# GNN message-passing kernel: narrower aggregation bands, weight and edge-offset loads moved to other stages, index loads issued one segment earlier, and a count stage cut to the live window width

A Trainium2 kernel in raw Bass, reviewed for correctness before it was run.

## The reference

~~~python
import numpy as np
import jax
import jax.numpy as jnp
def _softmax(x, axis=-1):
    return jax.nn.softmax(x, axis=axis)
def _gelu(x):
    return jax.nn.gelu(x, approximate=True)
def _silu(x):
    return jax.nn.silu(x)
def _sigmoid(x):
    return jax.nn.sigmoid(x)
def _layernorm(x, axis=-1, eps=1e-05):
    m = jnp.mean(x, axis=axis, keepdims=True)
    v = jnp.var(x, axis=axis, keepdims=True)
    return (x - m) / jnp.sqrt(v + eps)
def _scatter_add(tgt, idx, src, axis=0):
    return tgt.at[idx].add(src)
def _segment_sum(src, seg, n):
    return jax.ops.segment_sum(src, seg, n)
kernel_name = 'mk_gnn_preln_d1_gnn_r8_9f6caf'
def setup_inputs(seed: int=0):
    np.random.seed(seed)
    _w = jnp.asarray
    def _rec_inputs():
        import jax
        import jax.numpy as jnp
        _gk = jax.random.key(seed)
        x = -0.0005121 + 1.001 * jax.random.normal(jax.random.fold_in(_gk, 1), (6250, 64), jnp.float32)
        src = jax.random.randint(jax.random.fold_in(_gk, 2), (200000,), 0, 6250, jnp.int32)
        dst = jnp.minimum((6250 * jax.random.uniform(jax.random.fold_in(_gk, 3), (200000,)) ** 2.0).astype(jnp.int32), 49999)
        _o = jnp.argsort(dst, stable=True)
        src = src[_o]
        dst = dst[_o]
        edge_attr_16 = 0.000714719 + 1.00021 * jax.random.normal(jax.random.fold_in(_gk, 11), (200000, 16), jnp.float32)
        return (x, src, dst, edge_attr_16)
    x, src, dst, edge_attr_16 = _rec_inputs()
    def _L0_gnn_setup():
        import jax, jax.numpy as jnp
        import numpy as np
        N_NODES = 6250
        N_EDGES = 25000
        NODE_F = 64
        EDGE_F = 16
        HID = 32
        LAT = 16
        def _glorot(key, shape):
            fan_in, fan_out = (shape[0], shape[1])
            lim = np.sqrt(6.0 / (fan_in + fan_out))
            return jax.random.uniform(key, shape, jnp.float32, -lim, lim)
        def _nnconv(x, src, dst, edge_attr, w1, b1, w2, b2, root_w, root_b):
            h = jax.nn.relu(edge_attr @ w1 + b1)
            w_e = (h @ w2 + b2).reshape(-1, HID, HID)
            msg = jnp.einsum('eh,eho->eo', x[src], w_e)
            agg = jax.ops.segment_sum(msg, dst, num_segments=N_NODES)
            cnt = jax.ops.segment_sum(jnp.ones((msg.shape[0], 1), x.dtype), dst, num_segments=N_NODES)
            agg = agg / jnp.maximum(cnt, 1.0)
            return agg + x @ root_w + root_b
        key = jax.random.key(seed)
        ks = jax.random.split(key, 24)
        inp = {'x': jax.random.normal(ks[0], (N_NODES, NODE_F), jnp.float32), 'edge_index': jax.random.randint(ks[1], (2, N_EDGES), 0, N_NODES, jnp.int64), 'edge_attr': jax.random.normal(ks[2], (N_EDGES, EDGE_F), jnp.float32), 'lin_in_w': _glorot(ks[3], (NODE_F, HID)), 'lin_in_b': jnp.zeros((HID,), jnp.float32), 'edge_w1': jnp.stack([_glorot(ks[4 + i], (EDGE_F, HID)) for i in range(3)]), 'edge_b1': jnp.zeros((3, HID), jnp.float32), 'edge_w2': jnp.stack([_glorot(ks[7 + i], (HID, HID * HID)) * 0.1 for i in range(3)]), 'edge_b2': jnp.zeros((3, HID * HID), jnp.float32), 'root_w': jnp.stack([_glorot(ks[10 + i], (HID, HID)) for i in range(3)]), 'root_b': jnp.zeros((3, HID), jnp.float32), 'lin_out_w': _glorot(ks[13], (HID, LAT)), 'lin_out_b': jnp.zeros((LAT,), jnp.float32), 'dec_w1': _glorot(ks[14], (LAT, HID)), 'dec_b1': jnp.zeros((HID,), jnp.float32), 'dec_w2': _glorot(ks[15], (HID, NODE_F)), 'dec_b2': jnp.zeros((NODE_F,), jnp.float32)}
        return inp
    _L0_gnn_all = _L0_gnn_setup()
    _L0_gnn_in = {k: v for k, v in _L0_gnn_all.items() if k in ('lin_in_w', 'lin_in_b', 'edge_w1', 'edge_b1', 'edge_w2', 'edge_b2', 'root_w', 'root_b', 'lin_out_w', 'lin_out_b', 'dec_w1', 'dec_b1', 'dec_w2', 'dec_b2')}
    del _L0_gnn_all
    return {'x': x, 'src': src, 'dst': dst, 'edge_attr_16': edge_attr_16, 'L0_gnn_lin_in_w': _L0_gnn_in['lin_in_w'], 'L0_gnn_lin_in_b': _L0_gnn_in['lin_in_b'], 'L0_gnn_edge_w1': _L0_gnn_in['edge_w1'], 'L0_gnn_edge_b1': _L0_gnn_in['edge_b1'], 'L0_gnn_edge_w2': _L0_gnn_in['edge_w2'], 'L0_gnn_edge_b2': _L0_gnn_in['edge_b2'], 'L0_gnn_root_w': _L0_gnn_in['root_w'], 'L0_gnn_root_b': _L0_gnn_in['root_b'], 'L0_gnn_lin_out_w': _L0_gnn_in['lin_out_w'], 'L0_gnn_lin_out_b': _L0_gnn_in['lin_out_b'], 'L0_gnn_dec_w1': _L0_gnn_in['dec_w1'], 'L0_gnn_dec_b1': _L0_gnn_in['dec_b1'], 'L0_gnn_dec_w2': _L0_gnn_in['dec_w2'], 'L0_gnn_dec_b2': _L0_gnn_in['dec_b2']}
def reference(x, src, dst, edge_attr_16, L0_gnn_lin_in_w, L0_gnn_lin_in_b, L0_gnn_edge_w1, L0_gnn_edge_b1, L0_gnn_edge_w2, L0_gnn_edge_b2, L0_gnn_root_w, L0_gnn_root_b, L0_gnn_lin_out_w, L0_gnn_lin_out_b, L0_gnn_dec_w1, L0_gnn_dec_b1, L0_gnn_dec_w2, L0_gnn_dec_b2):
    import jax
    import jax.numpy as jnp
    def _L0_gnn_ref(x, edge_index, edge_attr, lin_in_w, lin_in_b, edge_w1, edge_b1, edge_w2, edge_b2, root_w, root_b, lin_out_w, lin_out_b, dec_w1, dec_b1, dec_w2, dec_b2):
        import jax, jax.numpy as jnp
        import numpy as np
        N_NODES = 6250
        N_EDGES = 25000
        NODE_F = 64
        EDGE_F = 16
        HID = 32
        LAT = 16
        def _glorot(key, shape):
            fan_in, fan_out = (shape[0], shape[1])
            lim = np.sqrt(6.0 / (fan_in + fan_out))
            return jax.random.uniform(key, shape, jnp.float32, -lim, lim)
        def _nnconv(x, src, dst, edge_attr, w1, b1, w2, b2, root_w, root_b):
            h = jax.nn.relu(edge_attr @ w1 + b1)
            w_e = (h @ w2 + b2).reshape(-1, HID, HID)
            msg = jnp.einsum('eh,eho->eo', x[src], w_e)
            agg = jax.ops.segment_sum(msg, dst, num_segments=N_NODES)
            cnt = jax.ops.segment_sum(jnp.ones((msg.shape[0], 1), x.dtype), dst, num_segments=N_NODES)
            agg = agg / jnp.maximum(cnt, 1.0)
            return agg + x @ root_w + root_b
        src, dst = (edge_index[0], edge_index[1])
        h = jax.nn.relu(x @ lin_in_w + lin_in_b)
        for i in range(3):
            h = _nnconv(h, src, dst, edge_attr, edge_w1[i], edge_b1[i], edge_w2[i], edge_b2[i], root_w[i], root_b[i])
            h = jax.nn.relu(h)
        z = h @ lin_out_w + lin_out_b
        d = jax.nn.relu(z @ dec_w1 + dec_b1)
        return d @ dec_w2 + dec_b2
    edge_index = jnp.stack([src, dst])
    h = jnp.maximum(_layernorm(x, axis=-1), 0.0)
    x = x + _L0_gnn_ref(h, edge_index, edge_attr_16, L0_gnn_lin_in_w, L0_gnn_lin_in_b, L0_gnn_edge_w1, L0_gnn_edge_b1, L0_gnn_edge_w2, L0_gnn_edge_b2, L0_gnn_root_w, L0_gnn_root_b, L0_gnn_lin_out_w, L0_gnn_lin_out_b, L0_gnn_dec_w1, L0_gnn_dec_b1, L0_gnn_dec_w2, L0_gnn_dec_b2)
    return x
_drawn_inputs = setup_inputs
def setup_inputs(seed=0):
    import zlib
    import numpy as np
    out = dict(_drawn_inputs(seed))
    spreads = {'L0_gnn_lin_in_b': (0.0, 0.598),
     'L0_gnn_edge_b1': (0.0, 2.0),
     'L0_gnn_edge_b2': (0.0, 0.1),
     'L0_gnn_root_b': (0.0, 0.8),
     'L0_gnn_lin_out_b': (0.0, 2.0),
     'L0_gnn_dec_b1': (0.0, 0.8),
     'L0_gnn_dec_b2': (0.0, 0.8)}
    factors = {'edge_attr_16': 8.0, 'L0_gnn_edge_w1': 8.0, 'L0_gnn_edge_w2': 5.675}
    for name, (base, spread) in spreads.items():
        noise = np.random.default_rng([zlib.crc32(name.encode()), seed]).standard_normal(out[name].shape)
        drawn = base * np.exp(spread * noise) if base else spread * noise
        out[name] = jnp.asarray(drawn.astype(out[name].dtype))
    for name, factor in factors.items():
        out[name] = (out[name] * factor).astype(out[name].dtype)
    return out
~~~

## The kernel before

This version passed the check below.

Parts that the change does not touch are left out, as marked.

~~~python
from contextlib import ExitStack
import concourse.bass as bass
from concourse import mybir
F32 = mybir.dt.float32
BF16 = mybir.dt.bfloat16
I32 = mybir.dt.int32
U32 = mybir.dt.uint32
ALU = mybir.AluOpType
ACT = mybir.ActivationFunctionType
AX = mybir.AxisListType
P = 128
N_NODES = 6250
N_EDGES = 200000
NODE_F = 64
EDGE_F = 16
HID = 32
LAT = 16
LAYERS = 3
EPS = 1e-5
JN = P // HID
GROUPS = -(-N_NODES // JN)
ROWS = -(-GROUPS // P)
GPAD = ROWS * P
GBANK = -(-GROUPS // 4)
GBANKS = [(b * GBANK, min(GBANK, GROUPS - b * GBANK)) for b in range(4)]
BAND = 512
BANDS = -(-GROUPS // BAND)
SUB = 6
SUBS = 3
SEG = SUB * SUBS
SEGS = 3
CHUNK = SEG * SEGS
CHUNKS = -(-N_EDGES // (P * CHUNK))
TILES = CHUNKS * CHUNK
TROWS = -(-TILES // P)
TPAD = TROWS * P
RING = 3
GRING = SEGS * SUBS
HE_SEGS = CHUNKS * SEGS + 2
WINDOWS = [(0, 11, 4), (11, 20, 3), (20, CHUNKS, 2)]
NGMAX = 4
WMAX = JN * NGMAX
K1 = HID + 1
PARTS = 3
PW = HID // 2
ROW_W = PARTS * PW
FAR = 1 << 20
LCM = 12
PRODUCTS = [(0, 2), (0, 1), (0, 0), (1, 1), (1, 0), (2, 0)]
def groups_of_tile(t):
    c = min(t // CHUNK, CHUNKS - 1)
    return next(ng for a, b, ng in WINDOWS if a <= c < b)
def groups_of_block(c):
    return max(groups_of_tile(t) for t in range(c * P, min((c + 1) * P, TILES)))
def gnn_program(nc, x_rows, src_t, dst_t, ea_t, w1_b, w2_b, root_b, root_bias, lin_w, lin_bias,
                lout_b, lout_bias, dec1_b, dec1_bias, dec2_b, dec2_bias, tile_ng, tile_valid,
                tile_scale, out):
    table = nc.dram_tensor("node_table", (GPAD * JN, ROW_W), U32, kind="Internal").ap()
    local_dram = nc.dram_tensor("local_of_edge", (P, TPAD), F32, kind="Internal").ap()
    table_rows = table.rearrange("(c p j) w -> p c (j w)", p=P, j=JN)
    with ExitStack() as ctx:
        def sb(name, shape, dt=F32):
            return ctx.enter_context(nc.sbuf_tensor(name, shape, dt))
        sem_list = []
        def sem(name):
            s = ctx.enter_context(nc.semaphore(name))
            sem_list.append(s)
            return s
        ps = ctx.enter_context(nc.psum_tensor("ps", [P, 8, 512], F32))
# ... lines 70 to 95 left out
        XM_W = PARTS * SUB * WMAX * PW
# ... lines 97 to 100 left out
        XW = ROWS * JN * NODE_F
# ... lines 102 to 105 left out
        LT_W = TROWS * P
# ... lines 107 to 114 left out
        cnt_b = mk_flat[:, 3200:3200 + RING * WMAX * HID // 2].bitcast(BF16).rearrange("p (d w) -> p d w", d=RING)
        he_ps = ps[:, 6:8, :].rearrange("p b c -> p (b c)").rearrange("p (a c) -> p a c", a=4)[:, 0:SUBS, :]
        contr = ps[:, 7, 256:512]
        r_parts = work[:, 0:RING * PARTS * 256].bitcast(BF16).rearrange("p (d a w) -> p d a w", d=RING, a=PARTS)
        r_rest = work[:, RING * PARTS * 256:RING * PARTS * 256 + RING * 512].rearrange("p (d w) -> p d w", d=RING)
        small = sb("small", [P, 8, ROWS * JN])
        ones = sb("ones", [P, 2], BF16)
        prew = sb("prew", [P, 2, P])
        biases = sb("biases", [P, 4])
        weights_in = ctx.enter_context(nc.semaphore("weights_in"))
        s_load = sem("s_load")
        s_w = sem("s_w")
        s_dve = sem("s_dve")
        s_act = sem("s_act")
        s_pe = sem("s_pe")
        s_pool = sem("s_pool")
        s_store = sem("s_store")
        idx_in = [sem(f"idx_in{i}") for i in range(RING)]
        ea_in = [sem(f"ea_in{i}") for i in range(RING)]
# ... lines 134 to 153 left out
        with nc.Block() as block:
            @block.sync
            def _(sp):
                sp.dma_start(dst_i, dst_t).then_inc(s_load, 16)
                sp.dma_start(ngt[:, :], tile_ng).then_inc(s_load, 16)
                sp.dma_start(small[:, 7, 0:TROWS], tile_scale).then_inc(s_load, 16)
                sp.dma_start(valid, tile_valid).then_inc(s_load, 16)
                sp.dma_start(prew[:, :, :], lin_w).then_inc(s_w, 16)
                sp.dma_start(biases[:, 0:1], lin_bias).then_inc(s_w, 16)
                sp.dma_start(x_in.rearrange("p (c w) -> p c w", c=ROWS), x_rows).then_inc(s_w, 16)
                sp.wait_ge(s_act, TROWS)
                sp.dma_start(local_dram, local[:, :]).then_inc(s_store, 16)
                sp.wait_ge(s_store, 16)
            @block.gpsimd
            def _(pool):
                nc.gpsimd.memset(ident[:, :], 0.0).then_inc(s_pool, 1)
                nc.gpsimd.iota(iota_i, pattern=[[1, NGMAX - 1 + BAND]], base=-(NGMAX - 1),
                               channel_multiplier=0).then_inc(s_pool, 1)
                pool.wait_ge(s_pool, 2)
                nc.gpsimd.affine_select(out=ident[:, :], in_=ident[:, :], compare_op=ALU.not_equal, fill=1.0,
                                        base=0, pattern=[[-1, P]], channel_multiplier=1).then_inc(s_pool, 1)
                pool.wait_ge(s_pool, 3)
                nc.gpsimd.memset(msg_t[:, :, :], 0.0)
                nc.gpsimd.memset(agg[:, :], 0.0)
# ... lines 178 to 271 left out
            def _(pe):
# ... lines 273 to 279 left out
                for a in range(2):
                    for c in range(ROWS):
# ... lines 282 to 284 left out
                        nc.tensor.transpose(ps[:, 4 + n % 4, 0:P],
                                            x_c[:, (2 * c + a) * P:(2 * c + a + 1) * P],
                                            ident[:, :]).then_inc(s_pe, 1)
                pe.wait_ge(s_act, TROWS + 1 + 2 * ROWS)
                pe.wait_ge(s_w, 48)
                for b in range(4):
                    w = GPAD // 4
# ... lines 292 to 296 left out
            def _(act):
                for c in range(TROWS):
                    act.wait_ge(s_pe, c + 1)
                    nc.scalar.copy(local[:, c * P:(c + 1) * P], ps[:, c % 4, 0:P]).then_inc(s_act, 1)
                act.wait_ge(s_dve, 12)
                nc.scalar.activation(small[:, 4, :], small[:, 3, :], ACT.Sqrt).then_inc(s_act, 1)
                for n in range(2 * ROWS):
                    act.wait_ge(s_pe, TROWS + n + 1)
                    nc.scalar.copy(x_t[:, n // ROWS, (n % ROWS) * P:(n % ROWS + 1) * P],
                                   ps[:, 4 + n % 4, 0:P]).then_inc(s_act, 1)
                act.wait_ge(s_w, 48)
                for b in range(4):
                    w = GPAD // 4
                    act.wait_ge(s_pe, TROWS + 2 * ROWS + b + 1)
                    nc.scalar.activation(node_h[:, b * w:(b + 1) * w], ps[:, b, 0:w], ACT.Relu,
                                         bias=biases[:, 0:1]).then_inc(s_act, 1)
        stage_end()
        need = nc.values_load(counts_i[0:1, 2 * TROWS:2 * TROWS + 1], min_val=1, max_val=LCM * GROUPS)
# ... lines 315 to 332 left out
                nc.vector.tensor_scalar(local[:, first * CHUNK:end * CHUNK], local[:, first * CHUNK:end * CHUNK],
                                        float(-JN * ng), None, ALU.add)
        with nc.Fori(0, n_passes) as _p:
            with nc.Block() as block:
                @block.vector
                def _(dve):
                    for c in range(TROWS):
                        if c >= 3:
                            dve.wait_ge(s_pe, c - 2)
                        nc.vector.tensor_tensor(into[:, c % 3, :, :],
                                                local[:, c * P:(c + 1) * P].unsqueeze(2).to_broadcast([P, P, WMAX]),
                                                iota_w[:, :].unsqueeze(1).to_broadcast([P, P, WMAX]),
                                                ALU.is_equal).then_inc(s_dve, 1)
                    nc.vector.tensor_copy(g0_band[:, :], g0[:, :])
                    nc.vector.drain()
                    next_windows()
                    dve.wait_ge(s_pe, TROWS)
                    nc.vector.tensor_tensor(cnt.rearrange("p c w -> p (c w)"), ps[:, 0, 0:TROWS * WMAX],
                                            valid, ALU.mult)
                @block.tensor
                def _(pe):
                    for c in range(TROWS):
                        pe.wait_ge(s_dve, c + 1)
                        for w in range(WMAX):
                            last = nc.tensor.matmul(ps[:, 0, c * WMAX + w:c * WMAX + w + 1], into[:, c % 3, :, w],
                                                    ones[:, 0:1], start=True, stop=True)
                        last.then_inc(s_pe, 1)
            stage_end()
            with nc.Fori(0, n_bands) as band:
                with nc.Block() as block:
                    @block.scalar
                    def _(act):
                        for c in range(TROWS):
                            if c >= RING:
                                act.wait_ge(s_pe, c - RING + 1)
                            nc.scalar.copy(cnt_b[:, c % RING, :].rearrange("p (w o) -> p w o", o=HID),
                                           cnt[:, c, :].unsqueeze(2).to_broadcast([P, WMAX, HID])).then_inc(s_act, 1)
                    @block.vector
                    def _(dve):
                        for c in range(TROWS):
                            if c >= RING:
                                dve.wait_ge(s_pe, c - RING + 1)
                            tile_onehot(c).then_inc(s_dve, 1)
                            if c:
                                dve.wait_ge(s_pe, c)
                                if c >= 2:
                                    dve.wait_ge(s_store, c - 1)
                                add_band(dve, c - 1, band).then_inc(s_store, 1)
                        dve.wait_ge(s_pe, TROWS)
                        dve.wait_ge(s_store, TROWS - 1)
                        add_band(dve, TROWS - 1, band)
                        nc.vector.tensor_scalar(g0_band[:, :], g0_band[:, :], float(-BAND), None, ALU.add)
                    @block.tensor
                    def _(pe):
                        for c in range(TROWS):
                            pe.wait_ge(s_dve, c + 1)
                            pe.wait_ge(s_act, c + 1)
                            if c >= 2:
                                pe.wait_ge(s_store, c - 1)
                            band_products([(g, cnt_b[:, c % RING, g * P:(g + 1) * P])
                                           for g in range(groups_of_block(c))], c).then_inc(s_pe, 1)
                stage_end()
        with nc.Block() as block:
            @block.vector
            def _(dve):
                nc.vector.tensor_scalar(recip[:, :], agg[:, 0:GROUPS], 1.0, None, ALU.max)
                nc.vector.drain()
                nc.vector.reciprocal(recip[:, :], recip[:, :])
        stage_end()
        with nc.Fori(0, LAYERS) as layer:
            h_r = work[:, 0:16 * P].rearrange("p (q w) -> p q w", q=4)
            tab = mk_flat[:, 0:ROWS * JN * ROW_W]
            tab_b = tab.bitcast(BF16).rearrange("p (c j s h) -> p c j s h", c=ROWS, j=JN, s=PARTS)
            quads = [(q * 4, min(4, ROWS - q * 4)) for q in range(-(-ROWS // 4))]
            with nc.Block() as block:
                @block.sync
                def _(sp):
                    for q, (c0, cn) in enumerate(quads):
                        sp.wait_ge(s_dve, 2 * q + 3)
                        sp.dma_start(table_rows[:, c0:c0 + cn, :],
                                     tab.bitcast(U32).rearrange("p (c w) -> p c w", c=ROWS)[:, c0:c0 + cn, :]
                                     ).then_inc(s_store, 16)
                    sp.dma_start(w2[:, :, :].rearrange("p k o -> p (k o)"),
                                 w2_b[bass.ds(layer, 1)].rearrange("a p w -> (a p) w")).then_inc(weights_in, 16)
                    sp.dma_start(w1[:, :], w1_b[bass.ds(layer, 1)].rearrange("a p w -> (a p) w")).then_inc(weights_in, 16)
                    sp.dma_start(rootw[:, :],
                                 root_b[bass.ds(layer, 1)].rearrange("a p w -> (a p) w")).then_inc(weights_in, 16)
                    sp.dma_start(rootbias[:, :],
                                 root_bias[bass.ds(layer, 1)].rearrange("a p w -> (a p) w")).then_inc(weights_in, 16)
                    sp.dma_start(local[:, :], local_dram).then_inc(weights_in, 16)
                    sp.wait_ge(s_store, 16 * len(quads))
                @block.tensor
                def _(pe):
                    for c in range(ROWS):
                        last = nc.tensor.transpose(ps[:, c // 4, (c % 4) * P:(c % 4 + 1) * P],
                                                   node_h[:, c * P:(c + 1) * P], ident[:, :])
                        if c % 4 == 3 or c == ROWS - 1:
                            last.then_inc(s_pe, 1)
                @block.scalar
                def _(act):
                    for q, (c0, cn) in enumerate(quads):
                        src = ps[:, q, 0:cn * P].rearrange("p (c j h) -> p c j h", c=cn, j=JN)
                        act.wait_ge(s_pe, q + 1)
                        nc.scalar.copy(tab_b[:, c0:c0 + cn, :, 0, :], src).then_inc(s_act, 1)
                        act.wait_ge(s_dve, 2 * q + 2)
                        rest = h_r[:, q, 0:cn * P].rearrange("p (c j h) -> p c j h", c=cn, j=JN)
                        nc.scalar.copy(tab_b[:, c0:c0 + cn, :, 1, :], rest).then_inc(s_act, 1)
                @block.gpsimd
                def _(pool):
                    nc.gpsimd.memset(agg[:, :], 0.0)
                @block.vector
                def _(dve):
                    nc.vector.tensor_copy(g0[:, :], g0_first[:, :]).then_inc(s_dve, 1)
                    for q, (c0, cn) in enumerate(quads):
                        src = ps[:, q, 0:cn * P].rearrange("p (c j h) -> p c j h", c=cn, j=JN)
                        rest = h_r[:, q, 0:cn * P].rearrange("p (c j h) -> p c j h", c=cn, j=JN)
                        dve.wait_ge(s_act, 2 * q + 1)
                        nc.vector.tensor_tensor(rest, src, tab_b[:, c0:c0 + cn, :, 0, :],
                                                ALU.subtract).then_inc(s_dve, 1)
                        dve.wait_ge(s_act, 2 * q + 2)
                        nc.vector.tensor_tensor(tab_b[:, c0:c0 + cn, :, 2, :], rest,
                                                tab_b[:, c0:c0 + cn, :, 1, :], ALU.subtract).then_inc(s_dve, 1)
            stage_end()
            with nc.Fori(0, n_passes) as _p:
                with nc.Block() as block:
                    @block.sync
                    def _(sp):
                        for n in range(2):
                            sp.dma_start(ea[0:SUB * EDGE_F, n, :, :].rearrange("p a e -> p (a e)"),
                                         ea_t[n]).then_inc(ea_in[n], 16)
                        with sp.Fori(0, CHUNKS) as i:
                            for s in range(SEGS):
                                sp.wait_ge(xm_done, i * (SEGS * SUBS) + (s * SUBS + 3))
                                sp.dma_start(idx[:, s, :],
                                             src_t[bass.ds(i * SEGS + s, 1)].rearrange("a p t -> (a p) t")
                                             ).then_inc(idx_in[s], 16)
                                sp.wait_ge(he_mm, i * SEGS + (s + 1))
                                sp.dma_start(ea[0:SUB * EDGE_F, (s + 2) % RING, :, :].rearrange("p a e -> p (a e)"),
                                             ea_t[bass.ds(i * SEGS + (s + 2), 1)].rearrange("a p w -> (a p) w")
                                             ).then_inc(ea_in[(s + 2) % RING], 16)
                    @block.gpsimd
                    def _(pool):
                        with pool.Fori(0, CHUNKS) as i:
                            for s in range(SEGS):
                                pool.wait_ge(idx_in[s], i * 16 + 16)
                                for q in range(SUBS):
                                    pool.wait_ge(xm_done, i * (SEGS * SUBS) + (s * SUBS + q + 1))
                                    nc.gpsimd.sem_inc(slot_taken, 1)
                                    for t in range(SUB):
                                        nc.gpsimd.indirect_dma_start(
                                            out=xg[:, s * SUBS + q, t, :], out_offset=None, in_=table,
                                            in_offset=bass.IndirectOffsetOnAxis(
                                                ap=idx[:, s, q * SUB + t:q * SUB + t + 1], axis=0),
                                        ).then_inc(gathered[s * SUBS + q], 16)
                        for n in range(GRING):
                            pool.wait_ge(gathered[n], CHUNKS * SUB * 16)
                    def he_rest(slot):
                        nc.vector.tensor_tensor(he_r[:, :, :], he32[:, slot, :, :], hp[:, slot, 0, :, 0:HID],
                                                ALU.subtract).then_inc(he_r1, 1)
                    def he_middle(slot):
                        nc.vector.tensor_copy(hp[:, slot, 1, :, 0:HID], he_r[:, :, :]).then_inc(he_mid, 1)
                    def he_low(slot):
                        nc.vector.tensor_tensor(hp[:, slot, 2, :, 0:HID], he_r[:, :, :],
                                                hp[:, slot, 1, :, 0:HID], ALU.subtract).then_inc(he_split, 1)
                    @block.vector
                    def _(dve):
                        nc.vector.sem_inc(xm_done, SEGS * SUBS)
                        dve.wait_ge(he_act, 1)
                        dve.wait_ge(weights_in, layer * 80 + 80)
                        he_rest(0)
                        dve.wait_ge(he_r1, 1)
                        he_middle(0)
                        dve.wait_ge(he_mid, 1)
                        he_low(0)
                        for first, end, ng in WINDOWS:
                            w = JN * ng
                            with dve.Fori(first, end) as i:
                                for s in range(SEGS):
# ... lines 511 to 516 left out
                                    nc.vector.tensor_scalar(mask[:, s, :, 0:w], eq[:, :, 0:w], -1, None,
                                                            ALU.mult).then_inc(mask_set, 1)
                                    dve.wait_ge(mask_set, i * SEGS + (s + 1))
                                    for q in range(SUBS):
                                        dve.wait_ge(gathered[s * SUBS + q], i * (SUB * 16) + SUB * 16)
                                        dve.wait_ge(units_done, i * (SEGS * SUBS) + (s * SUBS + q + 1))
                                        for a in range(PARTS):
                                            last = nc.vector.tensor_tensor(
# ... lines 525 to 529 left out
                                                ALU.bitwise_and)
                                        last.then_inc(xm_done, 1)
                                        if q == 0:
                                            dve.wait_ge(he_act, i * SEGS + (s + 2))
# ... lines 534 to 543 left out
                    def he_products(slot):
                        for a in range(SUBS):
                            last = nc.tensor.matmul(he_ps[:, a, 0:SUB * HID], ea[:, slot, a, :], w1[:, :],
                                                    start=True, stop=True)
                        last.then_inc(he_mm, 1)
                    @block.tensor
                    def _(pe):
                        nc.tensor.sem_inc(units_done, SUBS)
                        nc.tensor.sem_inc(he_mm, 1)
                        pe.wait_ge(weights_in, layer * 80 + 80)
                        for n in range(2):
                            pe.wait_ge(ea_in[n], 16)
                            if n:
                                pe.wait_ge(he_act, n)
                            he_products(n)
                        for first, end, ng in WINDOWS:
                            with pe.Fori(first, end) as i:
                                for s in range(SEGS):
                                    pe.wait_ge(ea_in[(s + 2) % RING], i * 16 + (16 if s == 0 else 32))
                                    pe.wait_ge(he_act, i * SEGS + (s + 2))
                                    if s == 0:
# ... lines 565 to 567 left out
                                    for q in range(SUBS):
                                        pe.wait_ge(xm_done, i * (SEGS * SUBS) + (s * SUBS + q + 10))
                                        pe.wait_ge(evac, i * (SEGS * SUBS) + (s * SUBS + q + 1))
                                        xb = xm[:, q, 0:PARTS * SUB * JN * ng * PW].bitcast(BF16).rearrange(
                                            "p (a u c) -> p a u c", a=PARTS, u=SUB * ng)
                                        for t in range(SUB):
                                            for g in range(ng):
                                                u = (t % 3) * ng + g
                                                for n, (a, b) in enumerate(PRODUCTS):
                                                    last = nc.tensor.matmul(
                                                        ps[:, 2 * q + t // 3, u * K1:(u + 1) * K1],
                                                        xb[:, a, t * ng + g, :], hp[:, s, b, q * SUB + t, :],
                                                        start=n == 0, stop=n == len(PRODUCTS) - 1)
                                        last.then_inc(units_done, 1)
                                pe.wait_ge(evac, i * (SEGS * SUBS) + (SEGS * SUBS + SUBS))
                                pe.wait_ge(he_act, i * SEGS + (SEGS + 2))
                                for k in range(K1):
                                    last = nc.tensor.matmul(contr[:, 0:CHUNK * ng], w2[:, k, :],
                                                            mk[:, k, 0:CHUNK * ng], start=k == 0, stop=k == K1 - 1)
                                last.then_inc(contr_done, 1)
                    def he_high(slot):
                        he = he_ps[:, :, 0:SUB * HID]
                        nc.scalar.activation(he32[:, slot, :, :].rearrange("p (a t) h -> p a (t h)", a=SUBS), he, ACT.Relu)
                        for a in range(SUBS):
                            last = nc.scalar.activation(hp[:, slot, 0, a * SUB:(a + 1) * SUB, 0:HID],
# ... lines 593 to 596 left out
                    def _(act):
# ... lines 598 to 602 left out
                        for first, end, ng in WINDOWS:
                            with act.Fori(first, end) as i:
                                for s in range(SEGS):
                                    for q in range(SUBS):
                                        n = s * SUBS + q
                                        if q == 0:
                                            act.wait_ge(he_mm, i * SEGS + (s + 4))
                                            act.wait_ge(units_done, i * (SEGS * SUBS) + (s * SUBS + 3))
                                            he_high((s + 2) % RING)
                                        act.wait_ge(units_done, i * (SEGS * SUBS) + (n + 4))
                                        nc.scalar.copy(
                                            mk[:, :, n * SUB * ng:(n + 1) * SUB * ng].rearrange(
# ... lines 615 to 622 left out
                with nc.Fori(0, n_bands) as band:
                    with nc.Block() as block:
                        @block.tensor
                        def _(pe):
                            def to_rows(c):
                                if c >= RING:
                                    pe.wait_ge(s_load, c - RING + 1)
                                for g in range(groups_of_block(c)):
                                    last = nc.tensor.transpose(ps[:, 4 + c % RING, g * P:(g + 1) * P],
# ... lines 632 to 635 left out
                            for c in range(TROWS):
# ... lines 637 to 639 left out
                                if c >= 2:
                                    pe.wait_ge(s_store, c - 1)
                                band_products([(g, r_parts[:, c % RING, a, g * P:(g + 1) * P])
                                               for g in range(groups_of_block(c)) for a in range(PARTS)],
                                              c).then_inc(s_w, 1)
                        @block.scalar
                        def _(act):
                            def high(c):
                                w = groups_of_block(c) * P
                                act.wait_ge(s_pe, c + 1)
                                if c >= RING:
                                    act.wait_ge(s_w, c - RING + 1)
                                nc.scalar.copy(r_parts[:, c % RING, 0, 0:w],
                                               ps[:, 4 + c % RING, 0:w]).then_inc(s_act, 1)
                            high(0)
                            for c in range(TROWS):
                                if c + 1 < TROWS:
                                    high(c + 1)
                                w = groups_of_block(c) * P
                                act.wait_ge(s_load, c + 1)
                                nc.scalar.copy(r_parts[:, c % RING, 1, 0:w],
                                               r_rest[:, c % RING, 0:w]).then_inc(s_pool, 1)
                        @block.vector
                        def _(dve):
# ... lines 664 to 669 left out
                            def add(c):
                                dve.wait_ge(s_w, c + 1)
                                if c:
                                    dve.wait_ge(s_store, c)
                                add_band(dve, c, band).then_inc(s_store, 1)
                            for c in range(TROWS):
                                w = groups_of_block(c) * P
                                if c >= RING:
                                    dve.wait_ge(s_w, c - RING + 1)
                                tile_onehot(c)
                                dve.wait_ge(s_act, c + 1)
                                nc.vector.tensor_tensor(r_rest[:, c % RING, 0:w], ps[:, 4 + c % RING, 0:w],
                                                        r_parts[:, c % RING, 0, 0:w],
                                                        ALU.subtract).then_inc(s_load, 1)
                                if c >= 1:
                                    low(c - 1)
                                if c >= 2:
                                    add(c - 2)
                            low(TROWS - 1)
                            add(TROWS - 2)
                            add(TROWS - 1)
                            nc.vector.tensor_scalar(g0_band[:, :], g0_band[:, :], float(-BAND), None, ALU.add)
                    stage_end()
            with nc.Block() as block:
                @block.tensor
                def _(pe):
                    for b, (g_at, g_n) in enumerate(GBANKS):
                        nc.tensor.matmul(ps[:, b, 0:g_n], rootw[:, :], node_h[:, g_at:g_at + g_n],
                                         start=True, stop=True).then_inc(s_pe, 1)
                @block.vector
                def _(dve):
                    nc.vector.tensor_tensor(agg[:, 0:GROUPS], agg[:, 0:GROUPS], recip[:, :], ALU.mult)
                    nc.vector.drain()
                    for b, (g_at, g_n) in enumerate(GBANKS):
                        dve.wait_ge(s_pe, b + 1)
                        nc.vector.tensor_tensor(agg[:, g_at:g_at + g_n], agg[:, g_at:g_at + g_n],
                                                ps[:, b, 0:g_n], ALU.add).then_inc(s_dve, 1)
                @block.scalar
                def _(act):
# ... lines 709 to 722 left out
        FW = GPAD // 4
        with nc.Block() as block:
            @block.sync
            def _(sp):
                sp.dma_start(wout, lout_b).then_inc(s_w, 16)
                sp.dma_start(biases[0:JN * LAT, 1:2], lout_bias).then_inc(s_w, 16)
                sp.dma_start(wdec1[0:JN * LAT, :], dec1_b).then_inc(s_w, 16)
                sp.dma_start(biases[:, 2:3], dec1_bias).then_inc(s_w, 16)
                sp.dma_start(wdec2, dec2_b).then_inc(s_w, 16)
                sp.dma_start(bdec2, dec2_bias).then_inc(s_w, 16)
                sp.dma_start(x_res, x_rows).then_inc(s_load, 16)
                sp.wait_ge(s_dve, ROWS + 1)
                sp.dma_start(out, y).then_inc(s_store, 16)
                sp.wait_ge(s_store, 16)
            @block.tensor
            def _(pe):
                pe.wait_ge(s_w, 96)
                for b in range(4):
                    nc.tensor.matmul(ps[0:JN * LAT, b, 0:FW], wout, node_h[:, b * FW:(b + 1) * FW],
                                     start=True, stop=True).then_inc(s_pe, 1)
                for b in range(4):
                    pe.wait_ge(s_act, b + 1)
                    nc.tensor.matmul(ps[:, 4 + b, 0:FW], wdec1[0:JN * LAT, :],
                                     z_t[0:JN * LAT, b * FW:(b + 1) * FW],
                                     start=True, stop=True).then_inc(s_pe, 1)
                pe.wait_ge(s_act, 8)
                for c in range(ROWS):
                    if c >= 4:
# ... lines 751 to 754 left out
            def _(act):
                act.wait_ge(s_w, 96)
                for b in range(4):
                    act.wait_ge(s_pe, b + 1)
                    nc.scalar.activation(z_t[0:JN * LAT, b * FW:(b + 1) * FW], ps[0:JN * LAT, b, 0:FW],
                                         ACT.Identity, bias=biases[0:JN * LAT, 1:2]).then_inc(s_act, 1)
                for b in range(4):
                    act.wait_ge(s_pe, 4 + b + 1)
                    nc.scalar.activation(d_t[:, b * FW:(b + 1) * FW], ps[:, 4 + b, 0:FW], ACT.Relu,
                                         bias=biases[:, 2:3]).then_inc(s_act, 1)
            @block.vector
            def _(dve):
                dve.wait_ge(s_w, 96)
                dve.wait_ge(s_load, 16)
                nc.vector.tensor_tensor(x_res, x_res, bdec2.unsqueeze(1).to_broadcast([P, ROWS, JN * NODE_F]),
                                        ALU.add).then_inc(s_dve, 1)
# ... lines 771 to 775 left out
def kernel(**inputs):
# ... lines 777 to 780 left out
    def diagonal(w, n):
# ... lines 782 to 785 left out
        return m
    def padded(x, n, fill=0):
        return np.concatenate([x, np.full((n - x.shape[0], *x.shape[1:]), fill, x.dtype)])
    def by_row(x):
        return np.ascontiguousarray(x)
    x = padded(a["x"], GPAD * JN)
    x_rows = by_row(x.reshape(ROWS, P, JN * NODE_F).transpose(1, 0, 2))
    def tiles(x, fill=0):
        return padded(x, TILES * P, fill).reshape(TILES, P, *x.shape[1:])[::-1]
    src_t = by_row(tiles(a["src"]).reshape(CHUNKS * SEGS, SEG, P).transpose(0, 2, 1))
    dst_t = by_row(padded(tiles(a["dst"], -1), TPAD, -1).reshape(TROWS, P, P).transpose(1, 0, 2).reshape(P, TPAD))
    ea = padded(tiles(a["edge_attr_16"]), HE_SEGS * SEG).reshape(HE_SEGS, SUBS, SUB, P, EDGE_F)
    ea_t = by_row(ea.transpose(0, 2, 4, 1, 3).reshape(HE_SEGS, SUB * EDGE_F, SUBS * P))
    w1_b = np.concatenate([diagonal(a["edge_w1"], SUB), np.tile(a["edge_b1"], SUB)[:, None, :]], 1)
    w2 = np.concatenate([a["edge_w2"], a["edge_b2"][:, None, :]], 1).reshape(LAYERS, K1, HID, HID)
    w2_b = by_row(diagonal(w2, JN).transpose(0, 2, 1, 3).reshape(LAYERS, P, K1 * P))
    root_b = diagonal(a["root_w"], JN)
    root_bias = np.tile(a["root_b"], JN)[:, :, None]
    lin_w = np.zeros((P, 2, P), a["lin_in_w"].dtype)
# ... lines 805 to 808 left out
    arrays = {
        "x_rows": x_rows, "src_t": src_t, "dst_t": dst_t, "ea_t": ea_t, "w1_b": w1_b, "w2_b": w2_b,
        "root_b": root_b, "root_bias": root_bias, "lin_w": lin_w,
        "lin_bias": np.tile(a["lin_in_b"], JN)[:, None],
        "lout_b": diagonal(a["lin_out_w"], JN), "lout_bias": np.tile(a["lin_out_b"], JN)[:, None],
        "dec1_b": diagonal(a["dec_w1"], JN), "dec1_bias": np.tile(a["dec_b1"], JN)[:, None],
        "dec2_b": diagonal(a["dec_w2"], JN), "dec2_bias": np.tile(a["dec_b2"], (P, JN)),
# ... lines 816 to 820 left out
    aps = {k: nc.dram_tensor(k, v.shape, mybir.dt.from_np(v.dtype), kind="ExternalInput").ap()
           for k, v in arrays.items()}
    aps["src_t"] = aps["src_t"].bitcast(U32)
    out = nc.dram_tensor("out_rows", (P, ROWS, JN * NODE_F), F32, kind="ExternalOutput").ap()
# ... lines 825 to 829 left out
~~~

## The change

The change shortens the critical path around each layer. Weight loads move from the table stage into the edge pass, where they overlap the first gathers. The `local` reload moves into two short stages that leave the sync queue idle, and each segment's gather indices are fetched one segment earlier. The degree-count stage handles only the `JN * groups_of_block(c)` columns a block can use, and `BAND = 256` reduces the padded aggregation width from 2048 to 1792 columns.

~~~diff
--- before.py
+++ after.py
@@ -22,9 +22,9 @@
 ROWS = -(-GROUPS // P)
 GPAD = ROWS * P
 GBANK = -(-GROUPS // 4)
 GBANKS = [(b * GBANK, min(GBANK, GROUPS - b * GBANK)) for b in range(4)]
-BAND = 512
+BAND = 256
 BANDS = -(-GROUPS // BAND)
 SUB = 6
 SUBS = 3
 SEG = SUB * SUBS
@@ -120,9 +120,8 @@
         small = sb("small", [P, 8, ROWS * JN])
         ones = sb("ones", [P, 2], BF16)
         prew = sb("prew", [P, 2, P])
         biases = sb("biases", [P, 4])
-        weights_in = ctx.enter_context(nc.semaphore("weights_in"))
         s_load = sem("s_load")
         s_w = sem("s_w")
         s_dve = sem("s_dve")
         s_act = sem("s_act")
@@ -338,23 +337,26 @@
                 def _(dve):
                     for c in range(TROWS):
                         if c >= 3:
                             dve.wait_ge(s_pe, c - 2)
-                        nc.vector.tensor_tensor(into[:, c % 3, :, :],
-                                                local[:, c * P:(c + 1) * P].unsqueeze(2).to_broadcast([P, P, WMAX]),
-                                                iota_w[:, :].unsqueeze(1).to_broadcast([P, P, WMAX]),
+                        w = JN * groups_of_block(c)
+                        nc.vector.tensor_tensor(into[:, c % 3, :, 0:w],
+                                                local[:, c * P:(c + 1) * P].unsqueeze(2).to_broadcast([P, P, w]),
+                                                iota_w[:, 0:w].unsqueeze(1).to_broadcast([P, P, w]),
                                                 ALU.is_equal).then_inc(s_dve, 1)
                     nc.vector.tensor_copy(g0_band[:, :], g0[:, :])
                     nc.vector.drain()
                     next_windows()
                     dve.wait_ge(s_pe, TROWS)
-                    nc.vector.tensor_tensor(cnt.rearrange("p c w -> p (c w)"), ps[:, 0, 0:TROWS * WMAX],
-                                            valid, ALU.mult)
+                    for c in range(TROWS):
+                        w = JN * groups_of_block(c)
+                        nc.vector.tensor_tensor(cnt[:, c, 0:w], ps[:, 0, c * WMAX:c * WMAX + w],
+                                                valid[:, c * WMAX:c * WMAX + w], ALU.mult)
                 @block.tensor
                 def _(pe):
                     for c in range(TROWS):
                         pe.wait_ge(s_dve, c + 1)
-                        for w in range(WMAX):
+                        for w in range(JN * groups_of_block(c)):
                             last = nc.tensor.matmul(ps[:, 0, c * WMAX + w:c * WMAX + w + 1], into[:, c % 3, :, w],
                                                     ones[:, 0:1], start=True, stop=True)
                         last.then_inc(s_pe, 1)
             stage_end()
@@ -364,10 +366,11 @@
                     def _(act):
                         for c in range(TROWS):
                             if c >= RING:
                                 act.wait_ge(s_pe, c - RING + 1)
-                            nc.scalar.copy(cnt_b[:, c % RING, :].rearrange("p (w o) -> p w o", o=HID),
-                                           cnt[:, c, :].unsqueeze(2).to_broadcast([P, WMAX, HID])).then_inc(s_act, 1)
+                            w = JN * groups_of_block(c)
+                            nc.scalar.copy(cnt_b[:, c % RING, 0:w * HID].rearrange("p (w o) -> p w o", o=HID),
+                                           cnt[:, c, 0:w].unsqueeze(2).to_broadcast([P, w, HID])).then_inc(s_act, 1)
                     @block.vector
                     def _(dve):
                         for c in range(TROWS):
                             if c >= RING:
@@ -392,8 +395,12 @@
                             band_products([(g, cnt_b[:, c % RING, g * P:(g + 1) * P])
                                            for g in range(groups_of_block(c))], c).then_inc(s_pe, 1)
                 stage_end()
         with nc.Block() as block:
+            @block.sync
+            def _(sp):
+                sp.dma_start(local[:, :], local_dram).then_inc(s_store, 16)
+                sp.wait_ge(s_store, 16)
             @block.vector
             def _(dve):
                 nc.vector.tensor_scalar(recip[:, :], agg[:, 0:GROUPS], 1.0, None, ALU.max)
                 nc.vector.drain()
@@ -411,16 +418,8 @@
                         sp.wait_ge(s_dve, 2 * q + 3)
                         sp.dma_start(table_rows[:, c0:c0 + cn, :],
                                      tab.bitcast(U32).rearrange("p (c w) -> p c w", c=ROWS)[:, c0:c0 + cn, :]
                                      ).then_inc(s_store, 16)
-                    sp.dma_start(w2[:, :, :].rearrange("p k o -> p (k o)"),
-                                 w2_b[bass.ds(layer, 1)].rearrange("a p w -> (a p) w")).then_inc(weights_in, 16)
-                    sp.dma_start(w1[:, :], w1_b[bass.ds(layer, 1)].rearrange("a p w -> (a p) w")).then_inc(weights_in, 16)
-                    sp.dma_start(rootw[:, :],
-                                 root_b[bass.ds(layer, 1)].rearrange("a p w -> (a p) w")).then_inc(weights_in, 16)
-                    sp.dma_start(rootbias[:, :],
-                                 root_bias[bass.ds(layer, 1)].rearrange("a p w -> (a p) w")).then_inc(weights_in, 16)
-                    sp.dma_start(local[:, :], local_dram).then_inc(weights_in, 16)
                     sp.wait_ge(s_store, 16 * len(quads))
                 @block.tensor
                 def _(pe):
                     for c in range(ROWS):
@@ -456,17 +455,26 @@
             with nc.Fori(0, n_passes) as _p:
                 with nc.Block() as block:
                     @block.sync
                     def _(sp):
-                        for n in range(2):
-                            sp.dma_start(ea[0:SUB * EDGE_F, n, :, :].rearrange("p a e -> p (a e)"),
-                                         ea_t[n]).then_inc(ea_in[n], 16)
+                        sp.dma_start(idx[:, 0, :], src_t[0]).then_inc(idx_in[0], 16)
+                        sp.dma_start(ea[0:SUB * EDGE_F, 0, :, :].rearrange("p a e -> p (a e)"),
+                                     ea_t[0]).then_inc(ea_in[0], 16)
+                        sp.dma_start(w1[:, :], w1_b[bass.ds(layer, 1)].rearrange("a p w -> (a p) w")).then_inc(s_w, 16)
+                        sp.dma_start(ea[0:SUB * EDGE_F, 1, :, :].rearrange("p a e -> p (a e)"),
+                                     ea_t[1]).then_inc(ea_in[1], 16)
+                        sp.dma_start(rootw[:, :],
+                                     root_b[bass.ds(layer, 1)].rearrange("a p w -> (a p) w")).then_inc(s_load, 16)
+                        sp.dma_start(rootbias[:, :],
+                                     root_bias[bass.ds(layer, 1)].rearrange("a p w -> (a p) w")).then_inc(s_load, 16)
+                        sp.dma_start(w2[:, :, :].rearrange("p k o -> p (k o)"),
+                                     w2_b[bass.ds(layer, 1)].rearrange("a p w -> (a p) w")).then_inc(s_load, 16)
                         with sp.Fori(0, CHUNKS) as i:
                             for s in range(SEGS):
-                                sp.wait_ge(xm_done, i * (SEGS * SUBS) + (s * SUBS + 3))
-                                sp.dma_start(idx[:, s, :],
-                                             src_t[bass.ds(i * SEGS + s, 1)].rearrange("a p t -> (a p) t")
-                                             ).then_inc(idx_in[s], 16)
+                                sp.wait_ge(xm_done, i * (SEGS * SUBS) + (s * SUBS + 6))
+                                sp.dma_start(idx[:, (s + 1) % RING, :],
+                                             src_t[bass.ds(i * SEGS + (s + 1), 1)].rearrange("a p t -> (a p) t")
+                                             ).then_inc(idx_in[(s + 1) % RING], 16)
                                 sp.wait_ge(he_mm, i * SEGS + (s + 1))
                                 sp.dma_start(ea[0:SUB * EDGE_F, (s + 2) % RING, :, :].rearrange("p a e -> p (a e)"),
                                              ea_t[bass.ds(i * SEGS + (s + 2), 1)].rearrange("a p w -> (a p) w")
                                              ).then_inc(ea_in[(s + 2) % RING], 16)
@@ -483,8 +491,9 @@
                                             out=xg[:, s * SUBS + q, t, :], out_offset=None, in_=table,
                                             in_offset=bass.IndirectOffsetOnAxis(
                                                 ap=idx[:, s, q * SUB + t:q * SUB + t + 1], axis=0),
                                         ).then_inc(gathered[s * SUBS + q], 16)
+                        pool.wait_ge(idx_in[0], CHUNKS * 16 + 16)
                         for n in range(GRING):
                             pool.wait_ge(gathered[n], CHUNKS * SUB * 16)
                     def he_rest(slot):
                         nc.vector.tensor_tensor(he_r[:, :, :], he32[:, slot, :, :], hp[:, slot, 0, :, 0:HID],
@@ -497,9 +506,8 @@
                     @block.vector
                     def _(dve):
                         nc.vector.sem_inc(xm_done, SEGS * SUBS)
                         dve.wait_ge(he_act, 1)
-                        dve.wait_ge(weights_in, layer * 80 + 80)
                         he_rest(0)
                         dve.wait_ge(he_r1, 1)
                         he_middle(0)
                         dve.wait_ge(he_mid, 1)
@@ -549,9 +557,9 @@
                     @block.tensor
                     def _(pe):
                         nc.tensor.sem_inc(units_done, SUBS)
                         nc.tensor.sem_inc(he_mm, 1)
-                        pe.wait_ge(weights_in, layer * 80 + 80)
+                        pe.wait_ge(s_w, 16)
                         for n in range(2):
                             pe.wait_ge(ea_in[n], 16)
                             if n:
                                 pe.wait_ge(he_act, n)
@@ -579,8 +587,9 @@
                                                         xb[:, a, t * ng + g, :], hp[:, s, b, q * SUB + t, :],
                                                         start=n == 0, stop=n == len(PRODUCTS) - 1)
                                         last.then_inc(units_done, 1)
                                 pe.wait_ge(evac, i * (SEGS * SUBS) + (SEGS * SUBS + SUBS))
+                                pe.wait_ge(s_load, 48)
                                 pe.wait_ge(he_act, i * SEGS + (SEGS + 2))
                                 for k in range(K1):
                                     last = nc.tensor.matmul(contr[:, 0:CHUNK * ng], w2[:, k, :],
                                                             mk[:, k, 0:CHUNK * ng], start=k == 0, stop=k == K1 - 1)
@@ -690,8 +699,12 @@
                             add(TROWS - 1)
                             nc.vector.tensor_scalar(g0_band[:, :], g0_band[:, :], float(-BAND), None, ALU.add)
                     stage_end()
             with nc.Block() as block:
+                @block.sync
+                def _(sp):
+                    sp.dma_start(local[:, :], local_dram).then_inc(s_store, 16)
+                    sp.wait_ge(s_store, 16)
                 @block.tensor
                 def _(pe):
                     for b, (g_at, g_n) in enumerate(GBANKS):
                         nc.tensor.matmul(ps[:, b, 0:g_n], rootw[:, :], node_h[:, g_at:g_at + g_n],
@@ -791,9 +804,9 @@
     x = padded(a["x"], GPAD * JN)
     x_rows = by_row(x.reshape(ROWS, P, JN * NODE_F).transpose(1, 0, 2))
     def tiles(x, fill=0):
         return padded(x, TILES * P, fill).reshape(TILES, P, *x.shape[1:])[::-1]
-    src_t = by_row(tiles(a["src"]).reshape(CHUNKS * SEGS, SEG, P).transpose(0, 2, 1))
+    src_t = by_row(padded(tiles(a["src"]), (CHUNKS * SEGS + 1) * SEG).reshape(CHUNKS * SEGS + 1, SEG, P).transpose(0, 2, 1))
     dst_t = by_row(padded(tiles(a["dst"], -1), TPAD, -1).reshape(TROWS, P, P).transpose(1, 0, 2).reshape(P, TPAD))
     ea = padded(tiles(a["edge_attr_16"]), HE_SEGS * SEG).reshape(HE_SEGS, SUBS, SUB, P, EDGE_F)
     ea_t = by_row(ea.transpose(0, 2, 4, 1, 3).reshape(HE_SEGS, SUB * EDGE_F, SUBS * P))
     w1_b = np.concatenate([diagonal(a["edge_w1"], SUB), np.tile(a["edge_b1"], SUB)[:, None, :]], 1)
~~~

## The check

The check is the build for the chip, then a run in the instruction-level simulator with its race detector on. The run must end, and the outputs must be finite and agree with the reference within bounds. The ways it can end:

A. it passes
B. a data race: two accesses to the same memory (SBUF, PSUM or DRAM) that nothing orders, a PSUM bank conflict among them
C. a semaphore race: a wait that different increments can meet, or an increment or clear that is not ordered with a wait and can change what the wait sees
D. deadlock or hang: instructions wait on each other for ever, whether the build finds the cycle, the simulator stops, or the run times out
E. NaN or inf turns up in an output or on the way
F. wrong values: finite, but they differ from the reference by more than the check allows
G. a read of memory that was never written or still holds another tile's data, or an access out of bounds
H. the build refuses the kernel: no space, an operand or instruction that the hardware rules do not allow, or a check of the builder such as low-precision accumulation
I. the chip stops the program with an error

## The review, before the run

Constants used below: GROUPS = 1563, ROWS = TROWS = 13, CHUNKS = 29, SEGS = SUBS = RING = 3. BANDS goes from 4 to 7.

**Index prefetch, the riskiest visible change.** Let g = 3i+s. Step g loads segment g+1 into slot `(s + 1) % RING`, after `sp.wait_ge(xm_done, i * (SEGS * SUBS) + (s * SUBS + 6))`.
- `xm_done` starts at 9, so the wait means 3g−3 finished subs, which is every sub of segment g−2. That segment was the slot's last user.
- Each of those subs waited for `gathered`, so the gathers that read the old indices have ended.
- At i=0 the thresholds are 6, 9 and 12. The first two are met by the initial 9. The third needs segment 0, whose slot is the one being overwritten.
- The last step needs 264 of a final 270.

**`idx_in` counts.** Slot 0 gets 16 from the prologue and 16 from every s=2 step. Slots 1 and 2 get 16 per trip. All three match `i * 16 + 16`. The extra load of segment 87 brings `idx_in[0]` to 480, which Pool drains with `CHUNKS * 16 + 16`. A slot's next DMA is issued only after Pool has passed the previous wait, so increments cannot be confused.

**Bounds.** `src_t` now has 88 segments: 1566 tiles padded to 1584. The largest index is 28·3+3 = 87. The padded segment is loaded but never gathered.

**Deadlock on the sync queue.** The load of ea(g+2) now sits behind XM g−2. PE needs ea(g+2) at the start of segment g. By then units g−1 are done, so XM g−2 is too. DVE in segment g−2 needs he only up to g−1. There is no cycle.

**Weights.** `w1` is guarded by `pe.wait_ge(s_w, 16)`. `rootw`, `rootbias` and `w2` share `s_load`, and PE waits for the full 48 before the first `w2` matmul. The Trainium skill's "DMA: Bandwidth & Descriptors" page says only the full count proves landing, and this waits for the full count. Repeating the wait each trip is harmless. Both semaphores are in `sem_list`, so `stage_end()` should clear them. The following band stage counts `s_load` and `s_w` from zero, so it relies on a clear in the omitted lines just before it. The root stage reads `rootw` and `rootbias` after PE's wait and the stage boundary. Loads repeat per pass, and at least one pass is expected because `need` has `min_val=1`.

**`local`.** It is changed only by the window shift in a pass. It is restored from `local_dram` before the layer loop and at the end of every layer, each time with `sp.wait_ge(s_store, 16)`. Previously it was loaded beside the table stage and stayed live with `agg`, `recip`, `rootw` and `node_h`, so aliasing with anything in its new stages is implausible. DVE's dropped wait is replaced by the stage boundary.

**Count stage.** Widths are 16 for blocks 0–4, 12 for 5–8 and 8 for 9–12. The producer `into[..., 0:w]`, the matmul loop, `cnt[:, c, 0:w]` and the `cnt_b` copy all use the same w. The consumer reads `groups_of_block(c) * P` columns, which equals `w * HID`. No unwritten column is read. Mixed block 4 keeps the maximum width and still multiplies by `valid`.

**BAND.** The iota range −3…255 still covers windows that straddle a band. `g0_band` drops by `BAND` per trip. Seven bands cover 1792 ≥ 1563 groups. Shared regions can only shrink, and per-group addition order is unchanged.

**Least trust.** The omitted helpers `band_products`, `add_band` and `n_bands` deserve the least trust. A hard-coded 4 or 512 would lose groups. A flat PSUM view indexed by BAND would put two ping-pong buffers in one bank, which the Trainium skill's "PSUM — Partial Sum Buffer" page calls a collision between engines. The visible code indexes banks explicitly, as in `ps[:, 4 + c % RING, ...]`, and derives sizes from BAND, so neither is likely.

Chances: A 86%, B 4%, C 2%, D 2%, E 0.5%, F 2.5%, G 1.5%, H 1%, I 0.5%.

Forecast: A.

## The result

The version passed the check.

## Which parts matter

Each of these was run through the same check:

- the change without its part at lines 368 to 396 (from `nc.scalar.copy(cnt_b[:, c % RING, :].rearrange("p (w o) -> p w o", o=H`) of the kernel before: read memory that it had not written, or went out of bounds ("RuntimeError: Attempt to read data for sbuf tensor mk (id: 33) accessed memory that's partially uninitialized")
- the change without its part at lines 583 to 795 (from `pe.wait_ge(he_act, i * SEGS + (SEGS + 2))`) of the kernel before: was refused by the build ("IndexError: For AP AP { tensor: Py(0x7feaac5468e0), offset: Int(0), ap: BoxedI64Pairs([[2304, 87], [18, 128], [1, 18]]), const_val: None, runtime_checks: RuntimeChecks(None), dep_tracking_offset: None }, index DynSlice(start=RuntimeValue(val=BinaryOp(left=RuntimeValue(val=BinaryOp(left=RuntimeValue(val=RegisterHandles(handles=(RegisterHandle(name="SP_SP___fori_1281_i_snap_1284", engine=SP),)), min_val=0, max_val=28, guaranteed_mod_val=0, out_of_modulus=1), right=RuntimeValue(val=3, min_val=3, max_val=3, guaranteed_mod_val=0, out_of_modulus=3), op=mult), ")

## Why

The areas below carry the risk. The leave-one-out runs decide one link in each of two of them, and the rest stands on counting and on the passing run.

**Count stage.** The producer writes `into[:, c % 3, :, 0:w]`, PE fills `JN * groups_of_block(c)` columns, DVE writes `cnt[:, c, 0:w]`, and ACT now reads `cnt[:, c, 0:w]`. The window boundaries fall at tiles 594 and 1080, so w is 16 for blocks 0 to 4, 12 for blocks 5 to 8 and 8 for blocks 9 to 12. Every reader uses the same w as its writer. `band_products` is handed `groups_of_block(c)` groups of P columns, which equals `w * HID`.

Leaving out the part at lines 368 to 396 restores the full-width read of `cnt[:, c, :]`. The simulator then stopped with "Attempt to read data for sbuf tensor mk (id: 33) accessed memory that's partially uninitialized". That fits columns 12 to 15 or 8 to 15 of later blocks, which nothing writes any more. The same part holds the first reload of `local`, so that run says nothing separate about the reload.

**Index prefetch.** With g = 3i+s, step g loads segment g+1 into slot `(s + 1) % RING`. The slot's previous user is segment g−2. The wait `(s * SUBS + 6)` means 3g+6 on a semaphore that starts at 9, so 3g−3 subs are finished, which is exactly segments 0 to g−2. Each finished sub had waited on `gathered`, so its gathers no longer read the slot.

Keeping the old `+ 3` would demand only segments 0 to g−3. At g=2 that threshold is 9, met at the start, and segment 3's indices could land on segment 0's. That variant is not run.

The counts on `idx_in[0]` also close. One prologue load and 29 loop loads give 480, and `pool.wait_ge(idx_in[0], CHUNKS * 16 + 16)` waits for 480 before the stage can end. The run without that wait is not run.

**Padded `src_t`.** The loop's last load uses 28·3+3 = 87, so the array needs 88 segments. With lines 583 to 795 left out, the build raised IndexError on an access pattern whose outer count is 87. This settles the padding. The same part holds `pe.wait_ge(s_load, 48)` and the layer-end reload of `local`. The build stopped first, so neither was tried alone.

**Weights.** `pe.wait_ge(s_w, 16)` precedes the first `he_products`. Three loads of 16 share `s_load`, and PE waits for all 48 before the first `w2` matmul. A wait for 16 or 32 could have been met by a mix of the three. `rootw` is read in the root stage, after the band stages; the read of `rootbias` lies in omitted lines. `s_w` and `s_load` are reused by the band stage from zero, so they must be cleared between. The clear lies in omitted lines, and the passing run is the evidence for it.

**`local`.** The window shift changes it during a pass, and `local_dram` restores it before the layer loop and at the end of every layer. Each reload has `sp.wait_ge(s_store, 16)` inside its own stage. This is why DVE may drop its `weights_in` wait.

**`BAND`.** Seven bands of 256 cover 1792 groups where 1563 are needed, and the decrement of `g0_band` uses the same constant. No run isolates this part. How many passes these inputs take is not shown either, so repeated weight loads over several passes may not have been exercised.

## On a chip

The simulator pass gives no measurement of whether the loads moved into the edge pass really overlap the gathers; no chip run is shown. The ordering of the weight loads should carry over, since the Trainium skill's "DMA: Bandwidth & Descriptors" page says only the full semaphore count proves that data has landed, and the code waits for all 48 on the three loads that share `s_load`.

## The review in hindsight

The forecast of A was right. Two steps decided it, and both match the runs. "No unwritten column is read" rested on giving writer and reader the same w, and the variant with the full-width ACT copy failed with an uninitialised read of `mk`. "The largest index is 28·3+3 = 87" called for 88 segments, and the variant with 87 was refused by the build. The threshold argument for the slot of segment g−2 was counted out correctly and is consistent with the pass, though no run isolates it.

One statement went further than the printed code, and one note was incomplete. "Shared regions can only shrink, and per-group addition order is unchanged" depends on helpers that are omitted; the passing run supports the result, not that exact wording. The note on "Mixed block 4" leaves out block 8, which covers tiles 1024 to 1151 and straddles the boundary at 1080. It keeps the larger width 12 by the same rule, so nothing follows from the omission.

## What to carry to other kernels

When a stage is cut to a narrower live width, follow that width through every later reader, because one reader left at full width reads memory that is no longer written. When a load is moved one step earlier in a loop, redo the largest index and the array's padding as well as the slot-release threshold, since the last trip now reaches one entry further. When several DMAs in flight together share one semaphore, wait for the sum of all their increments before using any of them.
